# A change to a kernel

A Trainium2 kernel in raw Bass. Each change is traced through the code before it is run; then its result is given, and at the end why.

## The inputs

The reference program's inputs, by name, type and shape:

~~~text
L0_attn_emb: float32 [8, 256, 128]
L0_attn_W1: float32 [128, 128]
L0_attn_W2: float32 [128, 128]
L0_attn_W3: float32 [128, 128]
L0_attn_Wo: float32 [128, 128]
L0_ffn_Wqkv: float32 [6, 128, 3072]
L0_ffn_q_scale: float32 [6, 64]
L0_ffn_k_scale: float32 [6, 64]
L0_ffn_Wo: float32 [6, 1024, 128]
L0_ffn_ln_g: float32 [6, 128]
L0_ffn_ln_b: float32 [6, 128]
L0_ffn_W1: float32 [6, 128, 682]
L0_ffn_b1: float32 [6, 682]
L0_ffn_W2: float32 [6, 341, 128]
L0_ffn_b2: float32 [6, 128]
L0_c: float32 [8, 128]
L0_wmod: float32 [128, 768]
~~~

## The kernel

This version passes the check below. Parts that the changes do not touch are left out, as marked.

~~~python
from contextlib import ExitStack
import concourse.bass as bass
from concourse import mybir
ACT = mybir.ActivationFunctionType
ALU = mybir.AluOpType
AX = mybir.AxisListType
F32 = mybir.dt.float32
BF16 = mybir.dt.bfloat16
F32R = mybir.dt.float32r
P = 128
B, N, E = 8, 256, 128
T = B * N
# ... lines 13 to 17 left out
H, D = 16, 64
INNER = H * D
W = 32
SPAN = 64
U = N // P
HC = H // 2
VD = D + 1
ON = 66
VW = (H // 2) * (D + 1) + 8
# ... lines 27 to 30 left out
HP = N + 1
NEG = -1e30
CREDIT = 4
# ... lines 34 to 38 left out
def build(nc, xT, w1s, w2s, w3T, woT, cT, wmod, wqkv, scales, wo, params, w1, w2, consts, out):
    with ExitStack() as ctx:
# ... lines 41 to 51 left out
        h0 = sb("h0", [P, B * HP])
        h1 = sb("h1", [P, B * HP])
# ... lines 54 to 66 left out
        k_t = sb("k_t", [P, H // 2, W + N])
        v_sb = sb("v_sb", [P, U, 4, VW])
        v_nat = sb("v_nat", [P, 2, H // 2, VD])
        x_hi = sb("x_hi", [P, U, P], F32R)
        x_lo = sb("x_lo", [P, U, P], F32R)
        norm2 = sb("norm2", [P, 2 * H])
        norml = sb("norml", [P, 2 * H])
        rnorm = sb("rnorm", [P, 2 * H])
        rmax = sb("rmax", [P, H])
        rden = sb("rden", [P, H])
# ... lines 77 to 93 left out
        t_cos = take(0, U, 2, INNER)
        t_sin = take(4096, 2, INNER)
        sq = take(6144, 2, INNER)
        q_t = take(8192, H // 2, P)
        s_sb = take(9216, 2, HC, SPAN)
        p_t = take(10240, H // 2, P)
        o_n = take(11264, INNER)
        o_t = take(12288, H // 2, P)
# ... lines 102 to 129 left out
        ps = ctx.enter_context(nc.psum_tensor("ps", [P, 8, 512], F32))
# ... lines 131 to 142 left out
        w_high w_split rope_ready x_high x_split q_proj k_proj v_proj squared roped
        normed guarded logged inverted rope_added q_scaled k_scaled q_turned k_turned q_copied k_copied v_copied v_moved
        scored maxed centred exped p_turned p_copied attended recip o_normed
        o_turned o_copied projected att_done final_done stored pe_waited
# ... lines 147 to 155 left out
        def ln_vector(dve, src, k):
            for c in range(NC):
                dve.wait_ge(s["ln_mean"], NC * k + c + 1)
                dve.tensor_tensor(ln_xc[:, c, :], src[:, c, :], ps[:, c, :], ALU.subtract)\
# ... lines 160 to 165 left out
        def ln_scalar(act, k):
# ... lines 167 to 169 left out
            for c in range(NC):
# ... lines 171 to 173 left out
                act.activation(ln_r[:, c, :], ln_r[:, c, :], ACT.Exp, scale=-0.5).then_inc(s["ln_rstd"], 1)
# ... lines 175 to 179 left out
        w_high w_split rope_ready x_high x_split q_proj k_proj v_proj squared roped
        normed guarded logged inverted rope_added q_scaled k_scaled q_turned k_turned q_copied k_copied v_copied v_moved
        scored maxed centred exped p_turned p_copied attended recip o_normed
        o_turned o_copied projected att_done
        a_scored a_exped a_pt_ready a_o_ready a_pv a_turned
        """.split()
        h0_b = h0[:, :].rearrange("p (b t) -> p b t", b=B)
        h1_b = h1[:, :].rearrange("p (b t) -> p b t", b=B)
        def snap(engine, value):
            return value if isinstance(value, int) else engine.snap(value)
        block = ctx.enter_context(nc.Block())
        @block.sync
        def _(sp):
# ... lines 193 to 206 left out
            def load_out(layer):
                sp.wait_ge(s["projected"], CREDIT + 16 * layer)
# ... lines 209 to 217 left out
            def move_v(pair, m):
# ... lines 219 to 223 left out
                for w in range(4):
                    for c in range(2):
                        lo, hi = max(W * (w - 1), 0), W * (w + 1)
                        sp.dma_start(v_sb[D * c + SPAN - (hi - lo):D * c + SPAN, m, w, 0:H // 2 * VD],
                                     v_nat[lo:hi, c, :, :].rearrange("p h d -> p (h d)"))\
                          .then_inc(s["v_moved"], 16)
            def carry_v(pair):
# ... lines 231 to 233 left out
                for c in range(2):
                    sp.dma_start(v_sb[D * c:D * c + W, 1, 0, 0:H // 2 * VD],
                                 v_sb[D * c + W:D * c + SPAN, 0, 3, 0:H // 2 * VD]).then_inc(s["v_moved"], 16)
            def two_steps(pair):
                move_v(pair, 0)
                carry_v(pair)
                move_v(pair, 1)
            def layer_body(layer, more):
                first = snap(sp, layer * B)
                if more:
                    load_qkv(layer + 1)
                with sp.Fori(1, B) as b:
                    two_steps(sp.snap(first + b))
                if more:
                    load_out(layer + 1)
                    two_steps(snap(sp, first + B))
                    load_ffn(layer + 1)
            load_qkv(0)
            load_out(0)
            load_ffn(0)
            sp.wait_ge(s["zeroed"], 6)
            two_steps(0)
            with sp.Fori(0, DEPTH - 1) as layer:
                layer_body(layer, True)
            layer_body(DEPTH - 1, False)
            for c in range(NC):
                sp.wait_ge(s["final_done"], 2 * c + 2)
                sp.dma_start(out[:, CH * c:CH * c + CH], x1[:, CH * c:CH * c + CH]).then_inc(s["stored"], 16)
            sp.wait_ge(s["stored"], 16 * NC)
        @block.gpsimd
        def _(pool):
            pool.memset(v_sb[:, :, :, :], 1.0).then_inc(s["a_zeroed"], 1)
            pool.memset(v_nat[:, :, :, :], 1.0).then_inc(s["zeroed"], 1)
            pool.memset(h0[:, :], 0.0).then_inc(s["zeroed"], 1)
# ... lines 268 to 279 stand in the diff
                for j, done in ((0, "q_scaled"), (1, "k_scaled")):
                    pool.wait_ge(s["rope_added"], CREDIT + 2 * n + j + 1)
                    x = t_cos[:, m, j, :].rearrange("p (h d) -> p h d", h=H)
                    pool.tensor_tensor(x, x, rnorm[:, H * j:H * j + H].unsqueeze(2).to_broadcast([P, H, D]),
                                       ALU.mult).then_inc(s[done], 1)
            def tables(layer):
                pool.wait_ge(s["w_s_loaded"], 16 * layer + 16)
                pool.wait_ge(s["rope_added"], CREDIT + 32 * layer)
                for m in range(U):
                    pool.tensor_tensor(rope[:, m, :, :],
                                       cst[:, C_ROPE + 4 * D * m:C_ROPE + 4 * D * (m + 1)]
                                       .rearrange("p (k d) -> p k d", k=4), scl[:, :, :], ALU.mult)
                pool.drain().then_inc(s["rope_ready"], 1)
            def split_weights(layer):
                pool.wait_ge(s["w_high"], CREDIT + layer + 1)
                pool.tensor_tensor(wqkv_lo[:, :], wqkv_sb[:, :], wqkv_hi[:, :].bitcast(F32), ALU.subtract)\
# ... lines 296 to 307 stand in the diff
                                   w1_hi[:, :, 0:HID].bitcast(F32), ALU.subtract).then_inc(s["w1_split"], 1)
                if more:
# ... lines 310 to 319 stand in the diff
            pool.memset(v_sb[:, :, :, :], 1.0).then_inc(s["zeroed"], 1)
            first_steps(0)
            with pool.Fori(0, DEPTH - 1) as layer:
                layer_body(layer, True)
            layer_body(DEPTH - 1, False)
        @block.tensor
        def _(pe):
            pe.wait_ge(s["mod_loaded"], 32)
            pe.wait_ge(s["silu_ready"], 1)
            for k in range(6):
                mm = pe.matmul(ps[:, 7, B * k:B * k + B], a_wm[:, E * k:E * k + E], a_sil, start=True, stop=True)
            mm.then_inc(s["mod_mm"], 1)
            pe.wait_ge(s["mod_ready"], 1)
            pe.wait_ge(s["const_loaded"], 16)
            def x_ready(pe, c):
                pe.wait_ge(s["x_loaded"], 16)
            ln_tensor(pe, x1_c, x_ready, 0)
            pe.wait_ge(s["ln_scaled"], B)
            pe.wait_ge(s["a_loaded"], 64)
            for u in range(T // P):
                mm = pe.matmul(ps[:, 4 + u // 4, P * (u % 4):][:, 0:P], a_h[:, P * u:P * u + P], a_w3,
                               start=True, stop=True)
            mm.then_inc(s["a_v_mm"], 1)
            for n, w in enumerate((a_w1, a_w2)):
                for g in range(AG):
                    i = n * AG + g
                    if i >= 4:
                        pe.wait_ge(s["a_roped"], i - 3)
                    for j in range(4):
                        mm = pe.matmul(ps[32 * j:32 * j + 32, i % 4, :], w[:, g, :],
                                       a_h[:, CH * j:CH * j + CH], start=True, stop=True)
                    mm.then_inc(s["a_proj"], 1)
# ... lines 352 to 361 left out
            def a_scores(i, k, half):
                pe.wait_ge(s["a_staged"], 2 * i + 2)
                pe.wait_ge(s["a_exped"], CREDIT + 8 * i - 4 + 4 * half)
                for q in range(4):
                    j, c = 2 * half + q % 2, q // 2
                    mm = pe.matmul(ps[:, j, N * c:N * c + N], a_qs[32 * j:32 * j + 32, k, c, :],
                                   a_ks[32 * j:32 * j + 32, k, :], start=True, stop=True,
                                   tile_position=(32 * j, 0))
                mm.then_inc(s["a_scored"], 1)
            def a_turn(i, half):
                pe.wait_ge(s["a_exped"], CREDIT + 8 * i + 4 * half + 4)
                pe.wait_ge(s["a_pt_ready"], CREDIT + 2 * i + half)
                for q in range(4):
                    for kh in range(2):
                        mm = pe.transpose(ps[:, 4 + q // 2, P * (2 * (q % 2) + kh):][:, 0:P],
                                          a_p[:, 4 * half + q, P * kh:P * kh + P], ident)
                mm.then_inc(s["a_turned"], 1)
            def a_attend(i, k):
# ... lines 380 to 383 left out
                for c in range(2):
                    for kh in range(2):
                        for j in range(4):
                            mm = pe.matmul(ps[32 * j:32 * j + 32, 6, P * c:P * c + P], a_vs[:, k, j, kh, :],
                                           a_pt[:, 2 * j + c, kh, :], start=(kh == 0), stop=(kh == 1),
                                           tile_position=(0, 32 * j), skip_group_check=True)
                mm.then_inc(s["a_pv"], 1)
            def a_turn_o(i):
                pe.wait_ge(s["a_o_copied"], i + 1)
                pe.wait_ge(s["a_o_ready"], CREDIT + i)
                for c in range(2):
                    mm = pe.transpose(ps[:, 7, P * c:P * c + P], a_of[:, c, :], ident)
                mm.then_inc(s["a_o_turned"], 1)
            def a_step(i, k, before=True, more=True):
# ... lines 398 to 403 left out
                if before:
# ... lines 405 to 408 left out
            a_step(0, 0, before=False)
            a_step(1, 1)
            with pe.Fori(1, AH - 1) as two:
                a_step(pe.snap(2 * two), 0)
                a_step(pe.snap(2 * two + 1), 1)
# ... lines 414 to 417 left out
            for b in range(B):
                for c in range(2):
                    mm = pe.matmul(ps[:, b // 2, N * (b % 2) + P * c:][:, 0:P],
                                   a_o[:, b // 2, c, b % 2, :, :].rearrange("p h d -> p (h d)"), a_wo,
                                   start=True, stop=True)
                if b % 2:
                    mm.then_inc(s["a_out_mm"], 1)
# ... lines 425 to 427 left out
            def q(pair, m):
                n = 2 * pair + m
                pe.wait_ge(s["x_split"], CREDIT + 2 * n + 2)
# ... lines 431 to 436 left out
            def v(pair, m, bank=6):
                n = 2 * pair + m
                pe.wait_ge(s["roped"], CREDIT + 4 * n + 4)
                pe.wait_ge(s["squared"], CREDIT + 2 * n + 2)
                project_in(m, 2, bank).then_inc(s["v_proj"], 1)
            def project_in(m, j, bank):
                for c in range(2):
                    w = slice(INNER * j + 512 * c, INNER * j + 512 * c + 512)
                    pe.matmul(ps[:, bank + c, :], x_lo[:, m, :], wqkv_hi[:, w], start=True, stop=False)
                for c in range(2):
                    w = slice(INNER * j + 512 * c, INNER * j + 512 * c + 512)
                    pe.matmul(ps[:, bank + c, :], x_hi[:, m, :], wqkv_lo[:, w], start=False, stop=False)
                    mm = pe.matmul(ps[:, bank + c, :], x_hi[:, m, :], wqkv_hi[:, w], start=False, stop=True)
                return mm
            def turn(bank, c, src):
                width = src.shape[1]
                for t in range(2):
                    r = slice(64 * t, 64 * t + 64)
                    mm = pe.transpose(ps[0:width, bank + t, 64 * c:64 * c + 64], src[r], ident[r, r],
                                      tile_position=(64 * t, 0))
                return mm
            def turn_k(pair, m, bank=0, out=None):
# ... lines 459 to 463 left out
                for c in range(H // 2):
                    mm = turn(bank, c, t_cos[:, m, 1, P * c:P * c + P])
                mm.then_inc(s["k_turned"], 1)
            def turn_q(pair, m, bank=4):
# ... lines 468 to 472 left out
                for c in range(H // 2):
                    mm = turn(bank, c, t_cos[:, m, 0, P * c:P * c + P])
                mm.then_inc(s["q_turned"], 1)
            def scores(pair, m, g):
# ... lines 477 to 481 left out
                for w in range(4):
                    first = int(m == 0 and w == 0)
                    for c in range(2):
                        r = slice(D * c, D * c + D)
                        pe.matmul(ps[W * w:W * w + W, 4 * g + c, 0:4 * SPAN],
                                  ident_bf[r, D * c:D * c + W],
                                  mask_bf[r, first, :, :].rearrange("p a b -> p (a b)"),
                                  start=True, stop=False, skip_group_check=True, tile_position=(D * c, W * w))
                for hh in range(4):
                    for w in range(4):
                        for c in range(2):
                            r = slice(D * c, D * c + D)
                            mm = pe.matmul(ps[W * w:W * w + W, 4 * g + c, SPAN * hh:SPAN * hh + SPAN],
                                           q_t[r, 4 * g + hh, W * w:W * w + W],
                                           k_t[r, 4 * g + hh, P * m + W * w:P * m + W * w + SPAN],
                                           start=False, stop=(hh == 3), skip_group_check=True,
                                           tile_position=(D * c, W * w))
                mm.then_inc(s["scored"], 1)
            def turn_p(pair, m, g):
# ... lines 501 to 507 left out
                for hh in range(4):
                    mm = turn(4, hh, s_sb[:, g, 2 * hh:2 * hh + 2, :].rearrange("p c k -> p (c k)"))
                mm.then_inc(s["p_turned"], 1)
            def attend(pair, m, g, over_q=True):
                n = 2 * pair + m
                if g == 0:
                    pe.wait_ge(s["v_moved"], CREDIT + 16 * (18 * pair + 8 + 10 * m))
                    pe.wait_ge(s["p_copied"], CREDIT + 2 * n + 2)
                    pe.sem_inc(s["pe_waited"], 1)
                elif over_q:
                    pe.wait_ge(s["roped"], CREDIT + 4 * n + 10)
                    pe.wait_ge(s["squared"], CREDIT + 2 * n + 5)
                    pe.sem_inc(s["pe_waited"], 1)
                for hh in range(4):
                    for w in range(4):
                        for c in range(2):
                            r = slice(D * c, D * c + D)
                            h = 4 * g + hh
                            mm = pe.matmul(ps[W * w:W * w + W, 4 - 2 * g + c, ON * hh:ON * hh + ON],
                                           p_t[r, h, W * w:W * w + W], v_sb[r, m, w, VD * h:VD * h + ON],
                                           start=True, stop=True, skip_group_check=True,
                                           tile_position=(D * c, W * w))
                mm.then_inc(s["attended"], 1)
            def turn_o(pair, m):
                n = 2 * pair + m
                pe.wait_ge(s["o_normed"], CREDIT + 2 * n + 2)
                pe.sem_inc(s["pe_waited"], 1)
                for c in range(H // 2):
                    mm = turn(2, c, o_n[:, P * c:P * c + P])
                mm.then_inc(s["o_turned"], 1)
            def project_out(n, scored=True):
                pe.wait_ge(s["o_copied"], CREDIT + n + 1)
                if scored:
# ... lines 541 to 550 stand in the diff
                n = 2 * pair + m
                scores(pair, m, 0)
                scores(pair, m, 1)
                q(pair + 1, m)
                k(pair + 1, m)
# ... lines 556 to 561 stand in the diff
                turn_q(*following(pair, m))
                v(pair + 1, m)
                turn_o(pair, m)
            def first_step(layer, pair):
                pe.wait_ge(s["v_copied"], CREDIT + 2 * pair + 2)
                scores(pair, 0, 0)
                scores(pair, 0, 1)
                q(pair + 1, 0)
                pe.wait_ge(s["f_done"], CREDIT + NC * layer)
                k(pair + 1, 0)
                turn_p(pair, 0, 0)
                turn_p(pair, 0, 1)
                attend(pair, 0, 0)
                attend(pair, 0, 1)
                turn_k(pair, 1)
                turn_q(pair, 1)
                v(pair + 1, 0)
                turn_o(pair, 0)
            def mean(layer, c):
                q = NC * layer + c
                pe.wait_ge(s["f_lower"], CREDIT + q + 1)
                pe.wait_ge(s["f_upper"], CREDIT + q + 1)
                if c == 2:
                    pe.wait_ge(s["f_centred"], CREDIT + q - 1)
                pe.matmul(ps[:, (6, 7, 6, 1)[c], :], mean_w, f_x[:, c % 2, :], start=True, stop=True)\
                  .then_inc(s["f_mean"], 1)
            def variance(layer, c):
                q = NC * layer + c
                pe.wait_ge(s["f_squared"], CREDIT + q + 1)
                if c == 0:
                    pe.wait_ge(s["f_centred"], CREDIT + q + 2)
                elif c < 3:
                    pe.wait_ge(s["f_log"], CREDIT + q)
                pe.matmul(ps[:, 1 if c == 3 else 7, :], mean_w, f_sq[:, c % 3, :], start=True, stop=True)\
                  .then_inc(s["f_var"], 1)
            def last_but_one(layer, pair):
                n = 2 * pair
                scores(pair, 0, 0)
                scores(pair, 0, 1)
                pe.wait_ge(s["v_copied"], CREDIT + n + 2)
                mean(layer, 0)
# ... lines 603 to 608 stand in the diff
                turn_k(pair, 1, out=n - 1)
                turn_q(pair, 1)
                turn_o(pair, 0)
            def last_step(layer, pair):
                n = 2 * pair + 1
                scores(pair, 1, 0)
                scores(pair, 1, 1)
                variance(layer, 0)
                mean(layer, 2)
# ... lines 618 to 623 stand in the diff
                turn_o(pair, 1)
                variance(layer, 2)
                project_out(n, scored=False)
            def feed_forward(layer, more):
                first = NC * layer
                def up(out, k, c, i):
                    w = slice(P * i, P * i + P)
                    pe.matmul(out, w1_lo[:, k, w], f_hi[:, c % 2, :], start=True, stop=False)
                    pe.matmul(out, w1_hi[:, k, w], f_lo[:, c % 2, :], start=False, stop=False)
                    return pe.matmul(out, w1_hi[:, k, w], f_hi[:, c % 2, :], start=False, stop=True)
                def gate_up(c, i):
                    k = 3 * c + i
                    pe.wait_ge(s["f_gated"], CREDIT + 3 * first + k - 1)
                    up(ps[:, 4 + k % 2, :], 1, c, i).then_inc(s["f_gate_up"], 1)
                def value_up(c, i):
                    pe.wait_ge(s["f_prod"], CREDIT + 3 * first + 3 * c + i)
                    up(ps[:, 6, :], 0, c, i).then_inc(s["f_value_up"], 1)
                def down(c, i):
                    at, size = HT[i]
                    pe.wait_ge(s["f_prod"], CREDIT + 3 * first + 3 * c + i + 1)
                    if i == 0:
                        pe.wait_ge(s["f_done"], CREDIT + first + c)
                    mm = pe.matmul(ps[:, 7, :], w2_sb[0:size, i, :], f_a[0:size, i, :],
                                   start=(i == 0), stop=(i == 2))
                    if i == 2:
                        mm.then_inc(s["f_down"], 1)
                pe.wait_ge(s["w_f_loaded"], 64 * layer + 64)
                pe.wait_ge(s["w1_split"], CREDIT + layer + 1)
                ahead = layer * B + B
                for c in range(NC):
# ... lines 654 to 658 left out
                    if c == 3 and more:
                        v(ahead, 0, 0)
# ... lines 661 to 663 left out
                    if c == 2 and more:
                        pe.wait_ge(s["w_split"], CREDIT + layer + 2)
                        pe.wait_ge(s["w_a_loaded"], 16 * layer + 32)
                        q(ahead, 0)
                        pe.wait_ge(s["att_done"], CREDIT + 16 * layer + 16)
                        pe.wait_ge(s["f_log"], CREDIT + first + NC)
                        k(ahead, 0, 0)
# ... lines 671 to 675 left out
                    if c == 3 and more:
                        second_q(ahead)
                    value_up(c, 2)
                    if c == 3 and more:
                        k(ahead, 1, 0)
# ... lines 681 to 686 left out
                if more:
                    turn_first(ahead)
            def second_q(pair):
                pe.wait_ge(s["roped"], CREDIT + 8 * pair + 2)
                pe.wait_ge(s["squared"], CREDIT + 4 * pair + 1)
                q(pair, 1)
            def turn_first(pair):
                turn_k(pair, 0, 4)
                pe.wait_ge(s["roped"], CREDIT + 8 * pair + 6)
# ... lines 696 to 698 left out
            def layer_body(layer, more):
                first = snap(pe, layer * B)
                first_step(layer, first)
                with pe.Fori(0, B - 2) as b:
                    pair = pe.snap(first + b)
                    step(pair, 1)
                    step(pair + 1, 0)
                step(snap(pe, first + (B - 2)), 1)
                last = snap(pe, first + (B - 1))
# ... lines 708 to 720 left out
            with pe.Fori(0, DEPTH - 1) as layer:
# ... lines 722 to 724 left out
        def _(act):
            act.preload_act_table_set("natural_log_exp_and_others")
            act.wait_ge(s["mod_loaded"], 32)
            act.activation(a_sil, a_cT, ACT.Exp, scale=-1.0).then_inc(s["silu_e"], 1)
# ... lines 729 to 749 left out
            def a_exps(i, half):
                act.wait_ge(s["a_negated"], 2 * i + half + 1)
                act.wait_ge(s["a_turned"], CREDIT + 2 * i - 1 + half)
                for q in range(4):
                    k = 4 * half + q
                    act.activation(a_p[:, k, :], ps[:, 2 * half + q // 2, N * (q % 2):][:, 0:N], ACT.Exp,
                                   bias=a_nmax[:, k:k + 1], scale=AH ** -0.5).then_inc(s["a_exped"], 1)
# ... lines 757 to 762 left out
            def a_stage_v(i, k):
                act.wait_ge(s["a_pv"], CREDIT + i - 1)
                act.activation(a_vs[:, k, :, :, :].rearrange("p j k d -> p j (k d)"),
                               a_v[:, :, bass.ds(i, 1), :, :].rearrange("p j i k d -> p j (i k d)"), ACT.Copy)\
# ... lines 767 to 778 left out
            with act.Fori(1, AH - 1) as two:
                a_step(act.snap(2 * two), 0)
                a_step(act.snap(2 * two + 1), 1)
# ... lines 782 to 784 left out
            def high(pair, b, m, done=None):
                n = 2 * pair + m
                col = b * HP + P * m
                act.wait_ge(s["v_proj"], CREDIT + n - 1)
                act.activation(x_hi[0:64, m, :], h0[0:64, bass.ds(col + 1, P)], ACT.Copy).then_inc(s["x_high"], 1)
                act.activation(x_hi[64:128, m, :], h0[64:128, bass.ds(col, P)], ACT.Copy).then_inc(s["x_high"], 1)
            def square_of(pair, m, j, banks):
                n = 2 * pair + m
                act.wait_ge(s["roped"], CREDIT + 4 * n + 2 * j + 2)
# ... lines 794 to 796 left out
            def inverse_norms(pair, m):
                n = 2 * pair + m
                act.wait_ge(s["guarded"], CREDIT + n + 1)
                act.activation(norml[:, :], norm2[:, :], ACT.Ln, scale=2.0 ** 24).then_inc(s["logged"], 1)
# ... lines 801 to 803 left out
                act.activation(rnorm[:, :], norml[:, :], ACT.Exp, scale=-0.5, bias=8.317766166719343)\
                   .then_inc(s["inverted"], 1)
            def copy_q(pair, m, banks=2):
                n = 2 * pair + m
                act.wait_ge(s["q_turned"], CREDIT + n + 1)
                act.wait_ge(s["scored"], CREDIT + 2 * n)
# ... lines 810 to 812 left out
            def copy_k(pair, m, banks=0):
                n = 2 * pair + m
                act.wait_ge(s["k_turned"], CREDIT + n + 1)
                act.wait_ge(s["scored"], CREDIT + 2 * n)
# ... lines 817 to 838 left out
            def copy_o(pair, m):
                n = 2 * pair + m
                act.wait_ge(s["o_turned"], CREDIT + n + 1)
                act.wait_ge(s["projected"], CREDIT + n)
# ... lines 843 to 845 left out
            def following(pair, b, m):
                return (pair, b, 1) if m == 0 else (pair + 1, b + 1, 0)
            def step(pair, b, m, stage=True):
                exps(pair, m, 0)
                copy_p(pair, m, 0)
                exps(pair, m, 1)
                if stage:
                    high(*following(pair + 1, b + 1, m))
                copy_p(pair, m, 1)
                square_of(pair + 1, m, 0, 1)
                square_of(pair + 1, m, 1, 3)
                after = following(pair, b, m)
                copy_k(after[0], after[2])
                copy_q(after[0], after[2])
                copy_o(pair, m)
                copy_v(pair + 1, m)
                inverse_norms(pair + 1, m)
# ... lines 863 to 872 left out
            def inverse_deviation(layer, c):
# ... lines 874 to 877 left out
                act.activation(f_sq[:, c % 3, :], f_sq[:, c % 3, :], ACT.Exp, scale=-0.5)\
# ... lines 879 to 915 left out
            def feed_forward(layer, more):
                ahead = layer * B + B
# ... lines 918 to 923 left out
                if more:
                    act.wait_ge(s["f_done"], CREDIT + NC * layer + 1)
                    high(ahead, 0, 0)
                    high(ahead, 0, 1)
# ... lines 928 to 932 left out
                if more:
                    square_of(ahead, 0, 0, 1)
                    square_of(ahead, 0, 1, 0)
                    copy_v(ahead, 0, 0)
                gates(layer, 3, (2,))
                if more:
                    high(ahead + 1, 1, 0)
                    act.preload_act_table_set("natural_log_exp_and_others")
                    first_steps(ahead)
# ... lines 942 to 949 left out
            def layer_body(layer, more):
                first = snap(act, layer * B)
                step(first, 0, 0)
                with act.Fori(0, B - 2) as b:
                    pair = act.snap(first + b)
                    step(pair, b, 1)
                    step(pair + 1, b + 1, 0)
                step(snap(act, first + (B - 2)), B - 2, 1, stage=False)
                last = snap(act, first + (B - 1))
# ... lines 959 to 972 left out
            with act.Fori(0, DEPTH - 1) as layer:
# ... lines 974 to 978 left out
        def _(dve):
# ... lines 980 to 982 left out
            dve.tensor_scalar(a_sil, a_sil, 1.0, None, ALU.add).then_inc(s["silu_1"], 1)
# ... lines 984 to 1002 left out
            for n, k in enumerate((2, 5)):
                dve.scalar_tensor_tensor(gate[:, n, :], mod[:, k, :], -1.0, gate[:, n, :], ALU.add, ALU.mult)\
                   .then_inc(s["gate_sign"], 1)
            for k in (1, 4):
                dve.tensor_scalar(mod[:, k, :], mod[:, k, :], 1.0, None, ALU.add).then_inc(s["gate_sign"], 1)
# ... lines 1008 to 1011 left out
            for b in range(B):
                dve.wait_ge(s["ln_normed"], b // 2 + 1)
                dve.tensor_scalar(a_h[:, N * b:N * b + N], xc[:, N * b:N * b + N], mod[:, 1, b:b + 1],
                                  mod[:, 0, b:b + 1], ALU.mult, ALU.add).then_inc(s["ln_scaled"], 1)
# ... lines 1016 to 1025 left out
            def a_stage(i, k):
                if not isinstance(i, int) or i >= 2:
                    dve.wait_ge(s["a_scored"], CREDIT + 2 * i - 2)
                dve.tensor_copy(a_qs[:, k, :, :].rearrange("p c (g t) -> p c g t", g=AG),
                                a_q[:, :, bass.ds(AT * i, AT)].rearrange("p g (c t) -> p c g t", c=2))\
                   .then_inc(s["a_staged"], 1)
                dve.tensor_copy(a_ks[:, k, :].rearrange("p (g t) -> p g t", g=AG),
                                a_k[:, :, bass.ds(AT * i, AT)]).then_inc(s["a_staged"], 1)
# ... lines 1034 to 1046 left out
            def a_normalise(i):
# ... lines 1048 to 1051 left out
                dve.tensor_tensor(a_o_i[:, :, :, bass.ds(i, 1), :].rearrange("p j c i d -> p c j (i d)"),
                                  o[:, :, :, 0:AD], a_rden[:, :, :].unsqueeze(3).to_broadcast([P, 2, 4, AD]),
                                  ALU.mult).then_inc(s["a_o_ready"], 1)
            def a_step(i, k, before=True, more=True, stage=True):
# ... lines 1056 to 1058 left out
                if before:
                    a_normalise(i - 1)
                if stage:
# ... lines 1062 to 1069 left out
            a_step(0, 0, before=False)
            a_step(1, 1)
            with dve.Fori(1, AH - 1) as two:
                a_step(dve.snap(2 * two), 0)
                a_step(dve.snap(2 * two + 1), 1)
            a_step(2 * AH - 2, 0, stage=False)
            a_step(2 * AH - 1, 1, more=False, stage=False)
            a_normalise(2 * AH - 1)
            for b in range(B):
                dve.wait_ge(s["a_out_mm"], b // 2 + 1)
                dve.scalar_tensor_tensor(x1[:, N * b:N * b + N], ps[:, b // 2, N * (b % 2):][:, 0:N],
                                         gate[:, 0, b:b + 1], x1[:, N * b:N * b + N], ALU.mult, ALU.add)\
# ... lines 1082 to 1085 left out
            def modulate(b):
                dve.wait_ge(s["ln_normed"], NC + b // 2 + 1)
                dve.tensor_scalar(h0[:, HP * b + 1:HP * b + HP], xc[:, N * b:N * b + N], mod[:, 4, b:b + 1],
                                  mod[:, 3, b:b + 1], ALU.mult, ALU.add).then_inc(s["h0_ready"], 1)
            def rope_products(pair, m, j, banks):
# ... lines 1091 to 1093 left out
                dve.wait_ge(s["rope_added"], CREDIT + 2 * n - 1 + j)
                src = pair_of_banks(banks)
                tc, ts = rope[:, m, 2 * j, :], rope[:, m, 2 * j + 1, :]
                dve.tensor_tensor(t_cos[:, m, j, :].rearrange("p (h d) -> p h d", h=H),
                                  src.rearrange("p a (h d) -> p (a h) d", h=8),
                                  tc.unsqueeze(1).to_broadcast([P, H, D]), ALU.mult).then_inc(s["roped"], 1)
                dve.tensor_tensor(t_sin[:, j, :].rearrange("p (h s d) -> p h s d", h=H, s=2),
                                  src.rearrange("p a (h s d) -> p (a h) s d", h=8, s=2)[:, :, ::-1, :],
                                  ts.rearrange("p (s d) -> p s d", s=2).unsqueeze(1)
                                  .to_broadcast([P, H, 2, D // 2]), ALU.mult).then_inc(s["roped"], 1)
            def norms(pair, m):
                n = 2 * pair + m
                for j in range(2):
                    dve.wait_ge(s["squared"], CREDIT + 2 * n + 1 + j)
                    dve.wait_ge(s["logged"], CREDIT + n)
                    dve.tensor_reduce(norm2[:, H * j:H * j + H], sq[:, j, :].rearrange("p (h d) -> p h d", h=H),
                                      AX.X, ALU.add).then_inc(s["normed"], 1)
                dve.wait_ge(s["normed"], CREDIT + 2 * n + 2)
                dve.tensor_scalar(norm2[:, :], norm2[:, :], 1e-24, None, ALU.max).then_inc(s["guarded"], 1)
            def centre(pair, m, g):
                n = 2 * pair + m
                dve.wait_ge(s["scored"], CREDIT + 2 * n + g + 1)
                src = pair_of_banks(2 * g)[:, :, 0:4 * SPAN].rearrange("p a (h k) -> p a h k", h=4)
                mx = rmax[:, HC * g:HC * g + HC].rearrange("p (h a) -> p a h", a=2)
                dve.tensor_reduce(mx, src, AX.X, ALU.max)\
                   .then_inc(s["maxed"], 1)
                dve.wait_ge(s["maxed"], CREDIT + 2 * n + g + 1)
                dve.wait_ge(s["p_turned"], CREDIT + 2 * n)
                dve.tensor_tensor(s_sb[:, g, :, :].rearrange("p (h a) k -> p a h k", a=2), src,
                                  mx.unsqueeze(3).to_broadcast([P, 2, 4, SPAN]), ALU.subtract).then_inc(s["centred"], 1)
            def normalise(pair, m, g):
                n = 2 * pair + m
                dve.wait_ge(s["attended"], CREDIT + 2 * n + g + 1)
                o = pair_of_banks(2 - g)[:, :, 0:4 * ON].rearrange("p a (h k) -> p a h k", h=4)
                rd = rden[:, HC * g:HC * g + HC].rearrange("p (a h) -> p a h", a=2)
                dve.reciprocal(rd, o[:, :, :, D]).then_inc(s["recip"], 1)
                dve.wait_ge(s["recip"], CREDIT + 2 * n + g + 1)
                dve.wait_ge(s["o_turned"], CREDIT + n)
                dve.tensor_tensor(o_n[:, HC * D * g:HC * D * (g + 1)]
                                  .rearrange("p (h a d) -> p a h d", a=2, h=4), o[:, :, :, 0:D],
                                  rd.unsqueeze(3).to_broadcast([P, 2, 4, D]), ALU.mult)\
                   .then_inc(s["o_normed"], 1)
            def residual(n, b, m):
                col = b * HP + (1 + P * m)
# ... lines 1138 to 1154 stand in the diff
                rope_products(pair + 1, m, 1, 3)
# ... lines 1156 to 1163 stand in the diff
                q = NC * layer + c
                dve.wait_ge(s["att_done"], CREDIT + 16 * layer + 4 * c + 4)
                dve.wait_ge(s["f_centred"], CREDIT + q - 1)
                dve.tensor_copy(f_x[0:64, c % 2, :].rearrange("p (b t) -> p b t", b=2),
                                h1_b[0:64, 2 * c:2 * c + 2, 1:HP]).then_inc(s["f_lower"], 1)
            def subtract_mean(layer, c):
                dve.wait_ge(s["f_mean"], CREDIT + NC * layer + c + 1)
                dve.tensor_tensor(f_xn[:, c, :], f_x[:, c % 2, :], ps[:, (6, 7, 6, 1)[c], :], ALU.subtract)\
                   .then_inc(s["f_centred"], 1)
            def divide(layer, c):
                q = NC * layer + c
                dve.wait_ge(s["f_rstd"], CREDIT + q + 1)
                dve.wait_ge(s["f_centred"], CREDIT + q + 1)
                dve.tensor_tensor(f_xn[:, c, :], f_xn[:, c, :], f_sq[:, c % 3, :], ALU.mult)\
                   .then_inc(s["f_normed"], 1)
                dve.wait_ge(s["f_normed"], CREDIT + q + 1)
                dve.tensor_scalar(f_xn[:, c, :], f_xn[:, c, :], par[:, L_G:L_G + 1], par[:, L_B:L_B + 1],
                                  ALU.mult, ALU.add).then_inc(s["f_scaled"], 1)
            def split(layer, c):
                q = NC * layer + c
                dve.wait_ge(s["f_scaled"], CREDIT + q + 1)
                dve.wait_ge(s["f_value_up"], CREDIT + 3 * NC * layer + 3 * max(c - 1, 0))
                dve.tensor_copy(f_hi[:, c % 2, :], f_xn[:, c, :]).then_inc(s["f_high"], 1)
                dve.wait_ge(s["f_high"], CREDIT + q + 1)
                dve.tensor_tensor(f_lo[:, c % 2, :], f_xn[:, c, :], f_hi[:, c % 2, :].bitcast(F32), ALU.subtract)\
                   .then_inc(s["f_split"], 1)
            def last_but_one(layer, pair):
                shift(layer, 0)
                centre(pair, 0, 0)
# ... lines 1193 to 1208 left out
                divide(layer, 0)
                split(layer, 0)
                divide(layer, 1)
                residual(2 * pair + 1, B - 1, 1)
                split(layer, 1)
                divide(layer, 2)
                shift(layer, 3)
            def feed_forward(layer, more):
                first = NC * layer
                def product(c, i):
                    size = HT[i][1]
                    k = 3 * first + 3 * c + i
                    dve.wait_ge(s["f_gated"], CREDIT + k + 1)
                    dve.wait_ge(s["f_value_up"], CREDIT + k + 1)
                    dve.wait_ge(s["f_down"], CREDIT + first + c)
                    dve.scalar_tensor_tensor(f_a[0:size, i, :], ps[0:size, 6, :],
                                             par[0:size, L_BA + i:L_BA + i + 1], f_g[0:size, i, :],
                                             ALU.add, ALU.mult).then_inc(s["f_prod"], 1)
                def add(c):
                    dve.wait_ge(s["f_down"], CREDIT + first + c + 1)
                    dve.scalar_tensor_tensor(h0_b[:, 2 * c:2 * c + 2, 1:HP],
                                             ps[:, 7, :].rearrange("p (b t) -> p b t", b=2), par[:, L_B2:L_B2 + 1],
                                             h1_b[:, 2 * c:2 * c + 2, 1:HP], ALU.add, ALU.add)\
                       .then_inc(s["f_done"], 1)
                ahead = layer * B + B
                dve.wait_ge(s["attended"], CREDIT + 32 * layer + 32)
                dve.wait_ge(s["o_turned"], CREDIT + 16 * layer + 16)
                for c in range(NC):
                    for i in range(3):
# ... lines 1238 to 1245 stand in the diff
                            split(layer, 3)
                        if c == 3 and i == 0 and more:
                            norms(ahead, 0)
                        if c == 3 and i == 1 and more:
                            rope_products(ahead, 1, 0, 1)
                    if c == 0:
                        subtract_mean(layer, 3)
                    if c == 2 and more:
                        dve.wait_ge(s["rope_ready"], CREDIT + layer + 2)
                        rope_products(ahead, 0, 0, 1)
# ... lines 1256 to 1262 stand in the diff
                    if not more:
                        dve.wait_ge(s["f_done"], CREDIT + first + c + 1)
                        for b in (2 * c, 2 * c + 1):
                            dve.scalar_tensor_tensor(x1[:, N * b:N * b + N], h0[:, HP * b + 1:HP * b + HP],
                                                     gate[:, 1, b:b + 1], x1[:, N * b:N * b + N],
                                                     ALU.mult, ALU.add).then_inc(s["final_done"], 1)
            def layer_body(layer, more):
                first = snap(dve, layer * B)
                step(first, 0, 0, before=False)
                with dve.Fori(0, B - 2) as b:
# ... lines 1273 to 1279 stand in the diff
                feed_forward(layer, more)
# ... lines 1281 to 1288 stand in the diff
            rope_products(0, 0, 0, 1)
# ... lines 1290 to 1296 stand in the diff
            with dve.Fori(0, DEPTH - 1) as layer:
                layer_body(layer, True)
            layer_body(DEPTH - 1, False)
def constants():
    import numpy as np
    f = np.float32
    c = np.zeros((P, C_END), f)
    c[:, C_ID:C_ID + P] = np.eye(P, dtype=f)
    c[:, C_MEAN:C_MEAN + P] = f(1 / 128)
    i = np.arange(P)
    c[:, C_SUM2:C_SUM2 + P] = (i[:, None] // 32 == i[None] // 32) & (i[:, None] % 16 == i[None] % 16)
    slot = np.arange(SPAN)[None]
    place = (i % W)[:, None]
    for first in range(2):
        seen = (slot >= place) & (slot <= place + W) & (slot >= W * first)
        at = C_MASK + SPAN * first
        c[:, at:at + SPAN] = np.where(seen, f(0), f(NEG))
    half = np.arange(0, D, 2, dtype=f)
    inv = f(1) / f(10000.0) ** (half / f(D))
    t = np.arange(N, dtype=f)
    freqs = (t[:, None] * inv[None]).astype(f)
    base = (half + f(0.4 * D)) / f(1.4 * D)
    power = (t - f(N // 2)) / f(W // 2)
    scale = (base[None] ** power[:, None]).astype(f)
    cos, sin = np.cos(freqs), np.sin(freqs)
    for m in range(U):
        r = slice(P * m, P * m + P)
        for k, (a, x) in enumerate(((8 * cos * scale, 1), (8 * sin * scale, -1), (cos / scale, 1), (sin / scale, -1))):
            at = C_ROPE + D * (4 * m + k)
# ... lines 1326 to 1329 left out
    both = np.concatenate([np.cos(fr), np.sin(fr) * sign], -1).reshape(AT, AG, 2 * AD)
# ... lines 1331 to 1370 left out
~~~

## The check

Each version is built for the chip and then run in the instruction-level simulator with its race detector on. The run must end, and the outputs must be finite and agree with the reference within bounds. A version can fail by a data race, a semaphore race, a deadlock, NaN or inf, wrong values, a read of memory that it has not written, or a refusal by the build. The simulator fills memory that was never written with NaN and refuses most reads of bytes that still belong to an earlier tile. The race detector takes semaphore waits and drains, with what follows from them, as order. Queue order serves between TensorE's matmuls and transposes, except in the row-tile case below; on another engine it does not order a compute instruction's write after an earlier compute instruction's read, whatever the distance. It also counts as data races, when nothing orders them, two engines on one PSUM bank and 32-partition quadrant, reads included; two matmuls from different row tiles of one tiling mode into one bank and quadrant; and two Pool instructions in which different Q7 cores both read or both write the same 16 partitions, the cores being counted from each operand's start partition. A wait on an engine's compute instruction covers its earlier compute instructions. Most reads of SBUF or PSUM bytes last written under another tensor's name are refused, padding included.

## Change 1, to the kernel above

~~~diff
--- before.py
+++ after.py
@@ -268,12 +268,21 @@
             pool.memset(w1_hi[:, :, :].bitcast(F32), 0.0).then_inc(s["zeroed"], 1)
             pool.memset(w1_lo[:, :, :].bitcast(F32), 0.0).then_inc(s["zeroed"], 1)
             pool.memset(k_t[:, :, :], 0.0).then_inc(s["zeroed"], 1)
-            def rotate(pair, m):
-                n = 2 * pair + m
-                for j in range(2):
-                    pool.wait_ge(s["roped"], CREDIT + 4 * n + 2 * j + 2)
-                    pool.tensor_tensor(t_cos[:, m, j, :], t_cos[:, m, j, :], t_sin[:, j, :], ALU.add)\
-                        .then_inc(s["rope_added"], 1)
+            def low(pair, b, m):
+                n = 2 * pair + m
+                col = b * HP + P * m
+                pool.wait_ge(s["x_high"], CREDIT + 2 * n + 2)
+                pool.tensor_tensor(x_lo[0:64, m, :], h0[0:64, bass.ds(col + 1, P)],
+                                  x_hi[0:64, m, :].bitcast(F32), ALU.subtract).then_inc(s["x_split"], 1)
+                pool.wait_ge(s["x_split"], CREDIT + 2 * n + 1)
+                pool.tensor_tensor(x_lo[64:128, m, :], h0[64:128, bass.ds(col, P)],
+                                  x_hi[64:128, m, :].bitcast(F32), ALU.subtract).then_inc(s["x_split"], 1)
+                pool.wait_ge(s["x_split"], CREDIT + 2 * n + 2)
+            def rotate(pair, m, j):
+                n = 2 * pair + m
+                pool.wait_ge(s["roped"], CREDIT + 4 * n + 2 * j + 2)
+                pool.tensor_tensor(t_cos[:, m, j, :], t_cos[:, m, j, :], t_sin[:, j, :], ALU.add)\
+                    .then_inc(s["rope_added"], 1)
             def scale(pair, m):
                 n = 2 * pair + m
                 pool.wait_ge(s["inverted"], CREDIT + n + 1)
@@ -296,12 +305,12 @@
                     .then_inc(s["w_split"], 1)
             def layer_body(layer, more):
                 first = snap(pool, layer * B)
-                with pool.Fori(0, B - 1) as b:
+                step(first, 0, 0)
+                with pool.Fori(0, B - 2) as b:
                     pair = pool.snap(first + b)
-                    scale(pair, 1)
-                    rotate(pair + 1, 0)
-                    scale(pair + 1, 0)
-                    rotate(pair + 1, 1)
+                    step(pair, b, 1)
+                    step(pair + 1, b + 1, 0)
+                step(snap(pool, first + (B - 2)), B - 2, 1, stage=False)
                 scale(first + (B - 1), 1)
                 pool.wait_ge(s["w1_high"], CREDIT + layer + 1)
                 pool.tensor_tensor(w1_lo[:, :, 0:HID], w1_sb[:, :].rearrange("p (k c) -> p k c", k=2),
@@ -310,10 +319,24 @@
                     split_weights(layer + 1)
                     tables(layer + 1)
                     first_steps(first + B)
+            def following(pair, b, m):
+                return (pair, b, 1) if m == 0 else (pair + 1, b + 1, 0)
+            def step(pair, b, m, stage=True):
+                after = following(pair, b, m)
+                scale(after[0], after[2])
+                rotate(pair + 1, m, 0)
+                if stage:
+                    low(*following(pair + 1, b + 1, m))
+                rotate(pair + 1, m, 1)
             def first_steps(pair):
-                rotate(pair, 0)
+                low(pair, 0, 0)
+                low(pair, 0, 1)
+                rotate(pair, 0, 0)
+                rotate(pair, 0, 1)
                 scale(pair, 0)
-                rotate(pair, 1)
+                rotate(pair, 1, 0)
+                low(pair + 1, 1, 0)
+                rotate(pair, 1, 1)
             split_weights(0)
             tables(0)
             pool.wait_ge(s["a_v_staged"], 2 * AH)
@@ -541,10 +564,13 @@
                     pe.wait_ge(s["centred"], CREDIT + 2 * n + 3)
                 else:
                     pe.wait_ge(s["att_done"], CREDIT + n)
-                for c in range(H // 2):
+                output(n, 0, H // 2 if not scored else 5)
+            def output(n, lo, hi):
+                for c in range(lo, hi):
                     mm = pe.matmul(ps[:, 0, 0:P], wo_sb[:, c, :], o_t[:, c, :], start=(c == 0),
-                                   stop=(c == H // 2 - 1))
-                mm.then_inc(s["projected"], 1)
+                                   stop=(c == H // 2 - 1), skip_group_check=True)
+                if hi == H // 2:
+                    mm.then_inc(s["projected"], 1)
             def following(pair, m):
                 return (pair, 1) if m == 0 else (pair + 1, 0)
             def step(pair, m):
@@ -556,6 +582,7 @@
                 turn_p(pair, m, 0)
                 project_out(n - 1)
                 turn_p(pair, m, 1)
+                output(n - 1, 5, H // 2)
                 attend(pair, m, 0)
                 attend(pair, m, 1)
                 turn_k(*following(pair, m), out=n - 1)
@@ -603,6 +630,7 @@
                 turn_p(pair, 0, 0)
                 project_out(n - 1)
                 turn_p(pair, 0, 1)
+                output(n - 1, 5, H // 2)
                 mean(layer, 1)
                 attend(pair, 0, 0)
                 attend(pair, 0, 1, over_q=False)
@@ -618,6 +646,7 @@
                 turn_p(pair, 1, 0)
                 project_out(n - 1)
                 turn_p(pair, 1, 1)
+                output(n - 1, 5, H // 2)
                 variance(layer, 1)
                 attend(pair, 1, 0)
                 attend(pair, 1, 1, over_q=False)
@@ -1138,17 +1167,7 @@
                 dve.wait_ge(s["projected"], CREDIT + n + 1)
                 dve.tensor_tensor(h1[:, bass.ds(col, P)], ps[:, 0, 0:P], h0[:, bass.ds(col, P)], ALU.add)\
                    .then_inc(s["att_done"], 1)
-            def low(pair, b, m):
-                n = 2 * pair + m
-                col = b * HP + P * m
-                dve.wait_ge(s["x_high"], CREDIT + 2 * n + 2)
-                dve.tensor_tensor(x_lo[0:64, m, :], h0[0:64, bass.ds(col + 1, P)],
-                                  x_hi[0:64, m, :].bitcast(F32), ALU.subtract).then_inc(s["x_split"], 1)
-                dve.tensor_tensor(x_lo[64:128, m, :], h0[64:128, bass.ds(col, P)],
-                                  x_hi[64:128, m, :].bitcast(F32), ALU.subtract).then_inc(s["x_split"], 1)
-            def following(pair, b, m):
-                return (pair, b, 1) if m == 0 else (pair + 1, b + 1, 0)
-            def step(pair, b, m, before=True, ahead=True):
+            def step(pair, b, m, before=True):
                 centre(pair, m, 0)
                 centre(pair, m, 1)
                 rope_products(pair + 1, m, 0, 1)
@@ -1156,8 +1175,6 @@
                 if before:
                     residual(2 * pair + m - 1, b if m else b - 1, 1 - m)
                 normalise(pair, m, 0)
-                if ahead:
-                    low(*following(pair + 1, b + 1, m))
                 normalise(pair, m, 1)
                 norms(pair + 1, m)
             def shift(layer, c):
@@ -1238,8 +1255,6 @@
                         product(c, i)
                         if c == 0 and i == 2:
                             split(layer, 2)
-                        if c == 1 and i < 2 and more:
-                            low(ahead, 0, i)
                         if c == 2 and i == 0:
                             divide(layer, 3)
                         if c == 2 and i == 1:
@@ -1256,7 +1271,6 @@
                         rope_products(ahead, 0, 1, 0)
                     if c == 3 and more:
                         rope_products(ahead, 1, 1, 0)
-                        low(ahead + 1, 1, 0)
                     add(c)
                     if c == 3 and more:
                         norms(ahead, 1)
@@ -1273,7 +1287,7 @@
                     pair = dve.snap(first + b)
                     step(pair, b, 1)
                     step(pair + 1, b + 1, 0)
-                step(snap(dve, first + (B - 2)), B - 2, 1, ahead=False)
+                step(snap(dve, first + (B - 2)), B - 2, 1)
                 last = snap(dve, first + (B - 1))
                 last_but_one(layer, last)
                 last_step(layer, last)
@@ -1281,8 +1295,6 @@
             for b in range(B):
                 modulate(b)
             dve.wait_ge(s["h0_ready"], B)
-            low(0, 0, 0)
-            low(0, 0, 1)
             dve.wait_ge(s["a_pt_ready"], CREDIT + 4 * AH)
             dve.wait_ge(s["a_pv"], CREDIT + 2 * AH)
             dve.wait_ge(s["rope_ready"], CREDIT + 1)
@@ -1290,7 +1302,6 @@
             rope_products(0, 0, 1, 0)
             norms(0, 0)
             rope_products(0, 1, 0, 1)
-            low(1, 1, 0)
             rope_products(0, 1, 1, 0)
             norms(0, 1)
             dve.memset(h1[:, :], 0.0)
~~~

### Trace

1. Hunks in order.
- Pool helpers: `low(pair, b, m)` arrives from VectorE (x_lo, x_hi, h0, `x_high`, `x_split`). `rotate` now takes one j.
- Pool `layer_body`: the loop becomes `step(first,0,0)`, six trips of two steps, and a last step with `stage=False`.
- Pool `following`, `step`, `first_steps`: new order.
- PE `project_out`: chunks 0..4 when scored, otherwise 0..7. `output(n, lo, hi)` writes ps bank 0 and increments `projected` only when hi is 8.
- PE `step`, `last_but_one`, `last_step`: `output(n - 1, 5, H // 2)` after the second `turn_p`.
- DVE: every `low`, plus `following` and the `ahead` argument, is removed.

2. Does `low` on Pool read finished h0 and x_hi bytes? It waits `x_high >= CREDIT + 2n + 2`, both ACT copies of n. Those copies read exactly `h0[0:64, ds(col+1,P)]` and `h0[64:128, ds(col,P)]`, the ranges `low` reads. Any order from the h0 writer to ACT's read therefore reaches Pool through `x_high`. For the next layer that order is printed: `act.wait_ge(s["f_done"], CREDIT + NC * layer + 1)` precedes `high(ahead,0,0)`, and `add(0)` wrote b = 0 and 1, which also covers `high(ahead + 1, 1, 0)`. ACT's start-up h0 wait is left out, but ACT reads the same bytes there. Closed.

3. Can Pool overwrite x_lo while PE reads it? Slot m was last used by n-2. `high` waits `v_proj >= CREDIT + n - 1`, so v of index n-2 is complete, and q and k stand before it on PE. `x_high` carries that to Pool. In the other direction, ACT rewriting x_hi under Pool's read needs v(n-2), and `q` waited for `x_split >= CREDIT + 2n + 2` of that index. Both close.

4. Can DVE's `add(c)` rewrite h0 while Pool still reads it? The last `low` of a layer is local index 15. PE's q for it follows its `x_split` wait, and PE's `down` matmuls come later. DVE waits `f_down` before `add`. The chain Pool, `x_split`, PE, `f_down`, DVE closes it.

5. Q7 cores: the second half of `low` starts at partition 64, so counted from its operand start core 0 takes partitions 64..79, while in `rotate`, `scale` or `tables` core 4 takes them. The Trainium skill's GPSIMD reference says consecutive Pool instructions are not a barrier between cores. Before that half stands `pool.wait_ge(s["x_split"], CREDIT + 2 * n + 1)`, the completion of the first half and so of all earlier Pool work. After it stands the wait for `2n + 2`. The first half starts at 0, so its cores match those of full-width instructions. Closed both ways.

6. Is the count of `low` right? `first_steps(p)` gives local indices 0, 1, 2. `step(first,0,0)` gives `following(first+1,1,0)` = (first+1,1,1), index 3. Loop b=0: `step(first,0,1)` gives (first+2,2,0), index 4, and `step(first+1,1,0)` gives index 5. Middle trip b=3: (first+5,5,0) and (first+5,5,1), indices 10 and 11. Last trip b=5: (first+7,7,0) = 14 and (first+7,7,1) = 15. The final step has `stage=False`. That makes 16 a layer in rising order, so `x_split` reaches 2n+2 exactly at index n. ACT's `high` calls in `step` have the same sequence and the same `stage=False`.

7. Are `scale` and `rotate` kept? Step (0,0): scale 1, rotate 2. Loop b=0: scale 2, rotate 3; scale 3, rotate 4. Last step: scale 14, rotate 15; then `scale(first + (B - 1), 1)` is 15. `first_steps` rotates 0 and 1 and scales 0. `rope_added` still rises in index order with j=0 before j=1, so 32 per layer matches `tables`.

8. Does a steady step lock? In step n Pool sits in `low(n+3)` between the rotates of n+2. ACT's `high(n+3)` follows `exps(n,1)` and waits for v(n+1), which PE issued in step n-1. The preceding ACT copies need scale(n), which Pool did at the head of step n-1. Nothing there needs rotate(n+2,1). The new `low(n+3)` also comes before PE's q(n+3) is reached. No cycle.

9. Does the layer boundary lock? Pool's low(ahead,0,0) now stands after the w1 split, `split_weights` and `tables`. PE's q(ahead,0) at c=2 already waits `w_split >= CREDIT + layer + 2`. The addition is `tables`, with `w_s_loaded` and `rope_added >= CREDIT + 32*(layer+1)`. The latter is Pool's own finished work. DVE needs `rope_ready` at the end of c=2 anyway. The lines that load w_s are left out; nothing printed makes that load wait on q(ahead,0).

10. Further in `first_steps`, `scale(pair,0)` needs DVE `norms(ahead,0)` (c=3, i=0) and ACT's inverse, which on ACT comes after `high(ahead + 1, 1, 0)`. That high waits only for v(ahead,0). `rotate(pair,1,0)` needs `rope_products(ahead,1,0,1)`, whose `rope_added` wait is 4p+1, met by rotate(p,0,0). `low(pair+1,1,0)` then finds `x_high` coming, and ACT needs no rotate(p,1,1) before it. At start-up the old DVE stream took the same low between the two rope products of m=1, so ACT's high cannot depend on the second. No cycle.

11. What went with DVE's removed `x_high` waits? `centre` has its own `p_turned` wait for s_sb, `norms` waits `squared`, `rope_products` waits `rope_added`, `normalise` waits `o_turned`. Each printed consumer has a direct wait. Lines 1091-1093 are left out, but its PSUM source comes through PE, whose q follows `x_split`, hence `x_high`.

12. The bank 0 group is now open across `turn_p(pair, m, 1)`. That turn writes `ps[0:width, 4 + t, ...]`, banks 4 and 5. The Trainium skill's PSUM page limits a start's clearing to its own bank and quadrants, so bank 0's bits survive. Chunk 0 starts, chunks 5..7 add, chunk 7 stops. Row tiles 0 and 64 of the turn are in other banks than the full-array matmuls.

13. Can another engine touch bank 0 meanwhile? `project_out` with n-1 waits `centred >= CREDIT + 2n + 1`, so centre(n,0) has left banks 0 and 1. The steady rope and square sources start at banks 2 and 6, and attend writes 4,5 and 2,3. `residual` waits `projected`, now after chunk 7. `turn_k` on bank 0 comes later with `out=n - 1`. `copy_o` and `load_out` wait `projected`, which also protects o_t and wo_sb.

14. Does the later `projected` lock? In `step` both `centre` calls come before `residual`, so ACT can produce the second half for `turn_p(…,1)`. In `last_but_one` DVE's lines 1193-1208 are left out; a residual before centre(pair,0,1) would lock, but no printed line shows that. The unscored call runs `output(n,0,8)` and increments once; each scored call has its tail in all three places.

15. Legality: Pool's operands are all SBUF, with no PSUM. Both inputs start at the same partition. An F32R output from Pool already exists in `wqkv_lo`, and `.bitcast(F32)` on x_hi is as before. `following` and `step` are defined before `layer_body` is called.

16. Weighing: no fault is met in the printed lines. The riskiest new access is Pool's 64..127 half beside full-width Pool work, closed by the two `x_split` waits around it. The remaining doubt lies in unseen orders: the w_s load and DVE's `last_but_one`. The forecast is a pass.

Verdict before the run: it passes the check (chance of passing: 87 in 100).

### Result

The version passed the check. It also gave the right result on a Trainium2 chip.

## Why change 1 passed

A near version failed with a data race:

~~~text
RaceCondition: Serialization hazard (Pool instruction with Q7 core 0 reading SBUF partitions 64-79 then Pool instruction with Q7 core 4 reading SBUF partitions 64-79): the earlier instruction is Pool instruction #19 and engine Pool is only synchronized with Pool instructions through #17 when the current instruction issues; two Q7 cores both reading, or both writing, the same 16 SBUF partitions at the same time can corrupt data and hang the Pool engine (seen on trn2 hardware). Make the Pool engine wait for the earlier instruction's completion before it issues the current one.
Earlier instruction:
[cut]
~~~

From that version to this one:

~~~diff
--- before.py
+++ after.py
@@ -275,12 +275,13 @@
                 pool.tensor_tensor(x_lo[0:64, m, :], h0[0:64, bass.ds(col + 1, P)],
                                   x_hi[0:64, m, :].bitcast(F32), ALU.subtract).then_inc(s["x_split"], 1)
+                pool.wait_ge(s["x_split"], CREDIT + 2 * n + 1)
                 pool.tensor_tensor(x_lo[64:128, m, :], h0[64:128, bass.ds(col, P)],
                                   x_hi[64:128, m, :].bitcast(F32), ALU.subtract).then_inc(s["x_split"], 1)
-            def rotate(pair, m):
-                n = 2 * pair + m
-                for j in range(2):
-                    pool.wait_ge(s["roped"], CREDIT + 4 * n + 2 * j + 2)
-                    pool.tensor_tensor(t_cos[:, m, j, :], t_cos[:, m, j, :], t_sin[:, j, :], ALU.add)\
-                        .then_inc(s["rope_added"], 1)
+                pool.wait_ge(s["x_split"], CREDIT + 2 * n + 2)
+            def rotate(pair, m, j):
+                n = 2 * pair + m
+                pool.wait_ge(s["roped"], CREDIT + 4 * n + 2 * j + 2)
+                pool.tensor_tensor(t_cos[:, m, j, :], t_cos[:, m, j, :], t_sin[:, j, :], ALU.add)\
+                    .then_inc(s["rope_added"], 1)
             def scale(pair, m):
                 n = 2 * pair + m
@@ -324,14 +325,17 @@
                 after = following(pair, b, m)
                 scale(after[0], after[2])
-                rotate(pair + 1, m)
+                rotate(pair + 1, m, 0)
                 if stage:
                     low(*following(pair + 1, b + 1, m))
+                rotate(pair + 1, m, 1)
             def first_steps(pair):
                 low(pair, 0, 0)
                 low(pair, 0, 1)
-                rotate(pair, 0)
+                rotate(pair, 0, 0)
+                rotate(pair, 0, 1)
                 scale(pair, 0)
+                rotate(pair, 1, 0)
                 low(pair + 1, 1, 0)
-                rotate(pair, 1)
+                rotate(pair, 1, 1)
             split_weights(0)
             tables(0)
~~~

Moving `low` from DVE to Pool is safest to doubt at its `64:128` half. Q7 cores count from the operand's start partition, so core 0 reads 64-79 there, while in a full-width `rotate` or `scale` core 4 does. The message states the deciding rule: two cores both reading, or both writing, the same 16 partitions need a completion wait between them. The Trainium skill's GPSIMD reference adds that consecutive Pool instructions are no barrier between cores.

Two lines supply the order. `pool.wait_ge(s["x_split"], CREDIT + 2 * n + 1)` completes the first half and all earlier Pool work before the shifted half. `pool.wait_ge(s["x_split"], CREDIT + 2 * n + 2)` completes the shifted half before whatever follows.

The near version had neither wait. Its message has core 0 first and core 4 second, which is the missing `2 * n + 2`. The pair is likely the `64:128` half of `low(pair, 0, 1)` as #19, then `rotate(pair, 0)`. That rotate's `roped` wait reaches back through PE's `x_split` wait only to `low(pair, 0, 0)`, which fits sync through #17. The missing `2 * n + 1` guards the opposite order; its removal alone was not run. In the kernel before the change the hazard was absent because `low` ran on DVE.

The trace in hindsight. The forecast was right. Step 5 decided it: it placed core 0 on 64..79, core 4 on the same partitions in full-width work, and a wait on each side of the shifted half. The counts in steps 6, 7, 8, 10 and 13 recompute, including 16 calls of `low` a layer and the `rope_added` wait of 4p+1. Steps 2, 9, 10, 11 and 14 leaned on left-out lines: ACT's start-up, the w_s load, ACT's `first_steps`, lines 1091-1093 and DVE's `last_but_one`. Step 15 took the dtype of `wqkv_lo` from an unprinted declaration. The pass settles the two ordering doubts named last, the w_s load and `last_but_one`, as no deadlock in the simulator; the correct chip run agrees.

To carry over. When half-width work starting at a non-zero partition moves onto Pool, count the Q7 cores from each operand's start and look for a completion wait both before and after it wherever full-width Pool instructions are neighbours, even if both sides only read the shared partitions.
